# A change to a kernel

A Trainium2 kernel in Tile. Each change is traced through the code before it is run; then its result is given, and at the end why.

## The inputs

From the reference program:

~~~python
kernel_name = 'mk_decoder_postln_d1_seqx_r4_1c490b'
~~~

The reference program's inputs, by name, type and shape:

~~~text
x: float32 [16, 256, 512]
fside_S2_0: float32 [256]
ctx_2048: float32 [16, 256, 512]
L0_attn_w_norm: float32 [512]
L0_attn_W_in: float32 [2576, 512]
L0_attn_w_conv: float32 [1024, 1, 4]
L0_attn_dt_bias: float32 [16]
L0_attn_A_log: float32 [16]
L0_attn_W_h2i: float32 [1024, 16]
L0_attn_W_out: float32 [512, 1024]
L0_xattn_k: float32 [32, 512]
L0_ffn_W: float32 [512, 512]
L0_ffn_b: float32 [512]
L0_ffn_lora_A: float32 [8, 16, 512]
L0_ffn_lora_B: float32 [8, 512, 16]
L0_ffn_gate_w: float32 [8, 512]
L0_ffn_gate_b: float32 [8]
~~~

## The kernel

This version passes the check below.

~~~python
from contextlib import ExitStack
import concourse.bass as bass
import concourse.tile as tile
from concourse import mybir
from concourse.masks import make_identity
from concourse._compat import with_exitstack
F32 = mybir.dt.float32
AF = mybir.ActivationFunctionType
ALU = mybir.AluOpType
AX = mybir.AxisListType
PSUM = bass.MemoryType.PSUM
P = 128
B, S, D = 16, 256, 512
KD = D // P
NTOK = B * S
DI = 1024
NI = DI // P
H1, NST = 16, 16
HT = H1 * NST // P
HH = P // NST
RMS_EPS = 1.1920929e-07
LN_EPS = 1e-05
GT = 512
TT = GT // P
GB = GT // S
NH = 8
HX = S // NH
NL = D // P
NE, R = 8, 16
HP = P // 2
BLOCKS_IN, SWAPPED_IN = (0, 1, 2, 3), (1, 3)
BLOCKS_OUT, SWAPPED_OUT = (1, 0, 3, 2), (2, 3)
PAIRS = ((2, 0), (3, 0), (3, 1), (2, 1), (1, 0), (3, 2))
QUADRANTS = (
    (2, 0, 0), (0, 0, 1), (3, 1, 0), (1, 1, 1),
    (0, 0, 0), (2, 0, 1), (1, 1, 0), (3, 1, 1),
    (3, 0, 0), (1, 0, 1), (2, 1, 0), (0, 1, 1),
)
ER = NE * R
def layer_norm_stats(nc, pool, nhalf, src, tag):
    st = pool.tile([P, 6], F32, tag=f"st_{tag}", name=f"st_{tag}")
    nc.vector.bn_stats(st, src)
    mv = pool.tile([P, 2], F32, tag=f"mv_{tag}", name=f"mv_{tag}")
    nc.vector.bn_aggr(mv, st)
    ve = pool.tile([P, 1], F32, tag=f"ve_{tag}", name=f"ve_{tag}")
    nc.vector.tensor_scalar_add(ve, mv[:, 1:2], LN_EPS)
    rs = pool.tile([P, 1], F32, tag=f"rs_{tag}", name=f"rs_{tag}")
    nc.gpsimd.tensor_tensor(rs, ve, nhalf[:, 0:1], ALU.pow)
    return mv, rs
@with_exitstack
def decoder_kernel(
    ctx: ExitStack,
    tc: tile.TileContext,
    x,
    xT,
    ctxT,
    skip,
    toep,
    w_norm,
    Wxi,
    Wz,
    Wbc,
    WdtT,
    w_conv,
    dt_bias,
    A_log,
    Wh2iT,
    WoutT,
    WffnT,
    b_ffn,
    WglT,
    gate_b,
    loraB,
    out,
):
    nc = tc.nc
    const = ctx.enter_context(tc.tile_pool(name="const", bufs=1))
    ident = const.tile([P, P], F32, name="ident")
    make_identity(nc, ident)
    nhalf = const.tile([P, TT], F32, name="nhalf")
    nc.gpsimd.memset(nhalf, -0.5)
    ctx.enter_context(tc.manual_schedule())
    dram = ctx.enter_context(tc.tile_pool(name="dram", bufs=1, space=bass.MemoryType.DRAM))
    SH = S // P
    first = [dram.tile([B, P, D], F32, name=f"first{i}") for i in range(SH)]
    wp = ctx.enter_context(tc.tile_pool(name="w", bufs=1))
    big = ctx.enter_context(tc.tile_pool(name="big", bufs=2))
    q2 = ctx.enter_context(tc.tile_pool(name="q2", bufs=2))
    q3 = ctx.enter_context(tc.tile_pool(name="q3", bufs=3))
    ps_t = ctx.enter_context(tc.tile_pool(name="ps_t", bufs=2, space=PSUM))
    ps_s = ctx.enter_context(tc.tile_pool(name="ps_s", bufs=2, space=PSUM))
    NQ, BQ = 2, B // 2
    def load_T(h):
        both = big.tile([P, NQ * NL * BQ * NH * NH + 10 * P], F32, tag="big", name="kv")
        kv, T = both[:, 0 : NQ * NL * BQ * NH * NH], both[:, NQ * NL * BQ * NH * NH :]
        T = T.rearrange("p (k l) -> p k l", l=P)
        nc.sync.dma_start(T, toep[h])
        return kv.rearrange("p (q k b j i) -> p q (k b) j i", q=NQ, k=NL, j=NH, i=NH), T
    def load_c(h):
        cT = q3.tile([P, NQ, 6, BQ * NH], F32, tag="cT", name="cT")
        nc.sync.dma_start(cT, ctxT[h])
        return cT
    def load_v(h):
        vn = q3.tile([P, D], F32, tag="vn", name="vn", bufs=1)
        sh, hs = divmod(h, P // NH)
        nc.sync.dma_start(vn, first[sh][:, hs * NH : (hs + 1) * NH, :])
        return vn
    def turned_v(vn):
        tr = ps_t.tile([P, NL, P], F32, tag="tr", name="tr")
        for k, blk in enumerate(BLOCKS_IN):
            nc.tensor.transpose(tr[:, k, :], vn[:, blk * P : (blk + 1) * P], ident)
        vT = q2.tile([P, NQ, NL, BQ * NH], F32, tag="vT", name="vT")
        nc.scalar.copy(
            vT.rearrange("p q k t -> p k q t"), tr.rearrange("p k (q t) -> p k q t", q=NQ)
        )
        return vT
    def products(vT, cT, kv, q):
        full = [P, NL * BQ // 2, NH, NH]
        for k in (0, NL // 2):
            blks = slice(k, k + NL // 2)
            last = nc.vector.tensor_tensor(
                kv[:, q, k * BQ : (k + NL // 2) * BQ],
                vT[:, q, blks].rearrange("p k (b i) -> p (k b) i", i=NH).unsqueeze(2)
                .to_broadcast(full),
                cT[:, q, 1 + k : 1 + k + NL // 2].rearrange("p k (b j) -> p (k b) j", j=NH).unsqueeze(3)
                .to_broadcast(full),
                ALU.mult,
            )
        return last
    with ExitStack() as s1:
        w1 = s1.enter_context(tc.tile_pool(name="w1", bufs=1))
        xp = s1.enter_context(tc.tile_pool(name="x1", bufs=2 * TT))
        p1 = s1.enter_context(tc.tile_pool(name="p1", bufs=1))
        p2 = s1.enter_context(tc.tile_pool(name="p2", bufs=2))
        gp = s1.enter_context(tc.tile_pool(name="gp", bufs=NI))
        ps_mm = s1.enter_context(tc.tile_pool(name="ps_mm", bufs=4, space=PSUM))
        xg = x.rearrange("b (c p) d -> (b c) p d", p=P)
        xTg = xT.rearrange("(k p) n -> p k n", p=P)
        NG = NTOK // GT
        def load_x(g):
            xs = []
            for t in range(TT):
                xt = xp.tile([P, D], F32, tag="xt", name="xt")
                nc.sync.dma_start(xt, xg[g * TT + t])
                xs.append(xt)
            return xs
        xnT = p1.tile([P, KD, GT], F32, name="xnT")
        Xs = {
            "11": xnT[:, 0:2, 0:S],
            "12": xnT[:, 0:2, S:],
            "21": xnT[:, 2:4, 0:S],
            "22": xnT[:, 2:4, S:],
        }
        XT = p1.tile([P, 4, 2, S], F32, name="XT")
        for i in range(4):
            Xs[f"T{i + 1}"] = XT[:, i]
        def load_xT(g, queue):
            queue.dma_start(xnT, xTg[:, :, g * GT : (g + 1) * GT])
        A11, A12, A22, S3, S1, S2, S4 = range(7)
        def token_sums(eng):
            eng.tensor_tensor(Xs["T1"], Xs["12"], Xs["11"], ALU.subtract)
            eng.tensor_tensor(Xs["T2"], Xs["22"], Xs["T1"], ALU.subtract)
            eng.tensor_tensor(Xs["T3"], Xs["22"], Xs["12"], ALU.subtract)
            eng.tensor_tensor(Xs["T4"], Xs["21"], Xs["T2"], ALU.subtract)
        def weight_sums(eng, w, p):
            eng.tensor_tensor(w[:, p, S1], w[:, p, S3], w[:, p, A22], ALU.add)
            eng.tensor_tensor(w[:, p, S2], w[:, p, S1], w[:, p, A11], ALU.subtract)
            eng.tensor_tensor(w[:, p, S3], w[:, p, A11], w[:, p, S3], ALU.subtract)
            eng.tensor_tensor(w[:, p, S4], w[:, p, A12], w[:, p, S2], ALU.subtract)
        xs_next = load_x(0)
        wn = wp.tile([P, KD], F32, name="wn")
        nc.scalar.dma_start(wn, w_norm.rearrange("(k p) -> p k", p=P))
        load_xT(0, nc.scalar)
        w_xi = big.tile([P, NI // 2, 7, 2, P], F32, tag="big", name="w_xi")
        for p in range(NI // 2):
            nc.sync.dma_start(w_xi[:, p, 0:4], Wxi[:, p])
        wc = w1.tile([P, NI, 4], F32, name="wc")
        nc.sync.dma_start(wc, w_conv.rearrange("(c p) o k -> p c (o k)", p=P))
        w_dt = w1.tile([P, KD, 2 * H1], F32, name="w_dt")
        nc.sync.dma_start(w_dt, WdtT.rearrange("(k p) t -> p k t", p=P))
        dtb = w1.tile([P, H1], F32, name="dtb")
        nc.sync.dma_start(dtb, dt_bias.partition_broadcast(P))
        expA = w1.tile([P, H1], F32, name="expA")
        nc.sync.dma_start(expA, A_log.partition_broadcast(P))
        w_z = big.tile([P, NI // 2, 7, 2, P], F32, tag="big", name="w_z")
        for p in range(NI // 2):
            nc.sync.dma_start(w_z[:, p, 0:4], Wz[:, p])
        w_bc = w1.tile([P, 2, 7, 2, P], F32, name="w_bc")
        nc.sync.dma_start(w_bc[:, :, 0:4], Wbc)
        w_h = w1.tile([P, 2, P], F32, name="w_h")
        nc.gpsimd.memset(w_h, 0.0)
        for q in range(4):
            nc.sync.dma_start(
                w_h[32 * q : 32 * q + H1],
                Wh2iT.rearrange("h (cc q i) -> q h cc i", q=4, i=P)[q],
            )
        w_o = w1.tile([P, NI, D], F32, name="w_o")
        nc.sync.dma_start(w_o, WoutT.rearrange("(c p) d -> p c d", p=P))
        xis = [p1.tile([P, GB, S + 3], F32, name=f"xi{i}") for i in range(4)]
        for t in xis:
            nc.gpsimd.memset(t[:, :, 0:3], 0.0)
        mean = w1.tile([P, 2, NST], F32, name="mean")
        nc.gpsimd.memset(mean, 0.0)
        nc.gpsimd.memset(mean[0:64, 0, :], 1.0 / 64)
        nc.gpsimd.memset(mean[64:128, 1, :], 1.0 / 64)
        sel = w1.tile([P, HT, 4, 2 * H1], F32, name="sel")
        nc.gpsimd.memset(sel, 0.0)
        def bank():
            return ps_mm.tile([P, 512], F32, tag="mm", name="mm")
        def product(ps, w, p, a, b, start=False, stop=False, upon=False):
            for kc in range(2):
                nc.tensor.matmul(
                    ps,
                    w[:, p, a, kc, :],
                    Xs[b][:, kc, :],
                    start=start and kc == 0,
                    stop=stop and kc == 1,
                    skip_group_check=upon,
                )
        def first_products(w, p, third):
            al, be = [
                ps_s.tile([P, 512], F32, tag="s", name="s") if third else bank() for _ in range(2)
            ]
            product(al[:, 0:S], w, p, A11, "11", start=True)
            product(al[:, S:], w, p, S2, "T2", stop=True)
            product(be[:, 0:S], w, p, S1, "T1", start=True)
            product(be[:, S:], w, p, S3, "T3", stop=True)
            return al, be
        def first_sums(al, be, to):
            u = p2.tile([P, S], F32, tag="u", name="u", bufs=3)
            nc.scalar.copy(u, al[:, 0:S])
            nc.vector.tensor_tensor(u, u, al[:, S:], ALU.add)
            nc.vector.tensor_tensor(to[3], u, be[:, S:], ALU.add)
            nc.vector.tensor_tensor(to[3], to[3], be[:, 0:S], ALU.add)
            return u
        def last_products(al, be, w, p):
            product(al[:, 0:S], w, p, A12, "21", upon=True)
            product(be[:, 0:S], w, p, S4, "22", upon=True)
            product(be[:, S:], w, p, A22, "T4", upon=True)
        def last_sums(al, be, u, to, func):
            nc.scalar.activation(to[0], al[:, 0:S], func)
            nc.vector.tensor_tensor(to[1], u, be[:, 0:S], ALU.add)
            nc.vector.tensor_tensor(to[2], u, be[:, S:], ALU.add)
        def rms(xs):
            ss = p2.tile([P, TT], F32, tag="ss", name="ss")
            for t in range(TT):
                sq = p2.tile([P, D], F32, tag="acc", name="sq", bufs=6)
                nc.scalar.activation(sq, xs[t], AF.Square, accum_out=ss[:, t : t + 1])
            ms = p2.tile([P, TT], F32, tag="ms", name="ms")
            nc.vector.tensor_scalar(ms, ss, 1.0 / D, RMS_EPS, ALU.mult, ALU.add)
            rstd = p2.tile([P, TT], F32, tag="rstd", name="rstd")
            nc.gpsimd.tensor_tensor(rstd, ms, nhalf, ALU.pow)
            return rstd
        def along_tokens(rstd):
            ps = ps_t.tile([P, GT], F32, tag="tr", name="rt")
            for t in range(TT):
                nc.tensor.matmul(
                    ps[:, t * P : (t + 1) * P],
                    rstd[:, t : t + 1].to_broadcast([P, P]),
                    ident,
                    start=True,
                    stop=True,
                )
            return ps
        def normed(rt):
            for kc in range(KD):
                nc.vector.scalar_tensor_tensor(
                    xnT[:, kc, :], xnT[:, kc, :], wn[:, kc : kc + 1], rt, ALU.mult, ALU.mult
                )
        bcs = [P, TT, H1]
        def dt_heads():
            d32 = ps_t.tile([P, P], F32, tag="tr", name="d32")
            for kc in range(KD):
                for q in range(TT):
                    nc.tensor.matmul(
                        d32[32 * q : 32 * (q + 1), :],
                        w_dt[:, kc, :],
                        xnT[:, kc, q * P : (q + 1) * P],
                        start=(kc == 0),
                        stop=(kc == KD - 1),
                    )
            dsb = p1.tile([P, P], F32, tag="dsb", name="dsb")
            nc.scalar.copy(dsb, d32)
            return dsb
        def widened(src, ht):
            wide = p2.tile([P, TT, HH, NST], F32, tag="wide", name="wide")
            nc.gpsimd.tensor_copy(
                wide,
                src[:, :, ht * HH : (ht + 1) * HH]
                .unsqueeze(3)
                .to_broadcast([P, TT, HH, NST]),
            )
            return wide
        def small(name):
            return p1.tile(bcs, F32, tag=name, name=name)
        def decays(dsb):
            dtok = ps_t.tile([P, TT, 2 * H1], F32, tag="tr", name="dtok")
            nc.tensor.transpose(dtok.rearrange("p t h -> p (t h)"), dsb, ident)
            dt, ab, e = small("dt"), small("ab"), small("e")
            nc.vector.tensor_tensor(
                dt, dtok[:, :, 0:H1], dtb.unsqueeze(1).to_broadcast(bcs), ALU.add
            )
            nc.vector.tensor_scalar(ab, dt, -1.0, None, ALU.mult)
            nc.vector.tensor_tensor(ab, ab, dt, ALU.max)
            nc.scalar.activation(e, ab, AF.Exp, scale=-1.0)
            yield
            u1, lg = small("u1"), small("lg")
            nc.vector.tensor_scalar_add(u1, e, 1.0)
            nc.scalar.activation(lg, u1, AF.Ln)
            yield
            same = small("same")
            nc.vector.tensor_scalar(same, u1, 1.0, None, ALU.is_equal)
            nc.vector.tensor_tensor(lg, lg, same, ALU.add)
            nc.vector.tensor_scalar_add(u1, u1, -1.0)
            nc.vector.tensor_tensor(u1, u1, same, ALU.add)
            nc.vector.reciprocal(u1, u1)
            nc.vector.tensor_tensor(lg, lg, u1, ALU.mult)
            nc.vector.tensor_tensor(lg, lg, e, ALU.mult)
            nc.vector.tensor_scalar(dt, dt, 0.0, None, ALU.max)
            nc.vector.tensor_tensor(dt, dt, lg, ALU.add)
            dA = small("dA")
            nc.vector.tensor_tensor(dA, dt, expA.unsqueeze(1).to_broadcast(bcs), ALU.mult)
            nc.scalar.activation(dA, dA, AF.Exp, scale=-1.0)
            dts[:] = [dt, dA]
            wides[:] = [widened(dt, 0), widened(dA, 0)]
            yield
        dts, wides = [], []
        def spread(wide):
            ps = ps_t.tile([P, GT], F32, tag="tr", name="bc")
            for t in range(TT):
                nc.tensor.transpose(
                    ps[:, t * P : (t + 1) * P],
                    wide[:, t].rearrange("p h n -> p (h n)"),
                    ident,
                )
            return ps
        for ht in range(HT):
            for q in range(4):
                nc.vector.tensor_reduce(
                    sel[:, ht, q, ht * HH : (ht + 1) * HH],
                    ident.rearrange("p (h n) -> p h n", n=NST),
                    AX.X,
                    ALU.add,
                )
        normed(along_tokens(rms(xs_next)))
        weight_sums(nc.gpsimd, w_xi, 0)
        token_sums(nc.vector)
        weight_sums(nc.gpsimd, w_xi, 1)
        nc.scalar.activation(expA, expA, AF.Exp)
        for p in range(NI // 2):
            weight_sums(nc.gpsimd, w_z, p)
        for p in range(2):
            weight_sums(nc.gpsimd, w_bc, p)
        def with_identity(w):
            for k, blk in enumerate(BLOCKS_OUT):
                own = w[:, k, blk * P : (blk + 1) * P]
                if blk in SWAPPED_OUT:
                    for a, b in ((0, HP), (HP, 0)):
                        half = own[:, a : a + HP]
                        nc.vector.tensor_tensor(half, half, ident[:, b : b + HP], ALU.add)
                else:
                    nc.vector.tensor_tensor(own, own, ident, ALU.add)
        def centred(w, cols):
            ps = ps_t.tile([P, 512], F32, tag="tr", name="mw")
            for kc in range(KD):
                nc.tensor.matmul(
                    ps[:, 0:cols], share, w[:, kc, :], start=(kc == 0), stop=(kc == KD - 1)
                )
            for kc in range(KD):
                nc.vector.tensor_tensor(w[:, kc, :], w[:, kc, :], ps[:, 0:cols], ALU.subtract)
        heads = {}
        for g in range(NG):
            xs = xs_next
            more = g + 1 < NG
            if more:
                xs_next = load_x(g + 1)
            else:
                cTs = [load_c(0), load_c(1)]
            accs, zs, silus = [], [], []
            def places(kind, p):
                if kind == "x":
                    two = [t[:, :, 3:] for t in (xis[2 * p % 4], xis[2 * p % 4 + 1])]
                    return [t[:, b, :] for t in two for b in range(GB)]
                if kind == "z":
                    two = [gp.tile([P, GT], F32, tag="zs", name="zs") for _ in range(2)]
                    zs.extend(two)
                else:
                    two = [p2.tile([P, GT], F32, tag=kind, name=kind) for _ in range(2)]
                    (Bs if kind == "b" else Cs).extend(two)
                return [t[:, b * S : (b + 1) * S] for t in two for b in range(GB)]
            Bs, Cs = [], []
            def mixed(c):
                xi = xis[c % 4]
                acc = p2.tile([P, GB, S], F32, tag="acc", name="acc", bufs=6)
                nc.vector.tensor_scalar(acc, xi[:, :, 3:], wc[:, c, 3:4], None, ALU.mult)
                for k in range(2, -1, -1):
                    nc.vector.scalar_tensor_tensor(
                        acc, xi[:, :, k : k + S], wc[:, c, k : k + 1], acc, ALU.mult, ALU.add
                    )
                accs.append(acc)
                silus.append(acc)
            def head_means(ht):
                xm = ps_t.tile([P, GT], F32, tag="tr", name="xm")
                for q in range(4):
                    nc.tensor.matmul(
                        xm[32 * q : 32 * (q + 1), :],
                        mean.rearrange("p h n -> p (h n)"),
                        accs[4 * ht + q].rearrange("p b s -> p (b s)"),
                        start=True,
                        stop=True,
                    )
                m = p2.tile([P, GT], F32, tag="acc", name="m", bufs=6)
                nc.scalar.copy(m, xm)
                return m
            def states(ht, m, dtS, dAS):
                nc.vector.tensor_tensor(m, m, dtS, ALU.mult)
                nc.vector.tensor_tensor(Bs[ht], Bs[ht], m, ALU.mult)
                for b in range(GB):
                    one = Bs[ht][:, b * S : (b + 1) * S]
                    nc.vector.tensor_tensor_scan(
                        one, dAS[:, b * S : (b + 1) * S], one, 0.0, ALU.mult, ALU.add
                    )
            def outputs(ht):
                nc.vector.tensor_tensor(Bs[ht], Bs[ht], Cs[ht], ALU.mult)
            kinds = {"x": w_xi, "z": w_z, "b": w_bc, "c": w_bc}
            order = [("x", 0), ("z", 0), ("x", 1), ("x", 2), ("z", 1), ("x", 3)]
            if g == 0:
                order = [("x", 0), ("x", 1), ("z", 0), ("x", 2), ("z", 1), ("x", 3)]
            order += [("b", 0), ("c", 1), ("z", 2), ("z", 3)]
            before = None
            def finish_products():
                kind, p, al, be, u, to = before
                last_products(al, be, kinds[kind], p)
            def finish_sums():
                kind, p, al, be, u, to = before
                last_sums(al, be, u, to, AF.Silu if kind == "z" else AF.Copy)
                ready, silus[:] = silus[:], []
                for acc in ready:
                    nc.scalar.activation(acc, acc, AF.Silu)
                if kind == "x":
                    mixed(2 * p)
                    mixed(2 * p + 1)
                if kind == "z":
                    nc.scalar.activation(to[1], to[1], AF.Silu)
                    nc.scalar.activation(zs[2 * p + 1], zs[2 * p + 1], AF.Silu)
            for i, (kind, p) in enumerate(order):
                if g == 1 and i == 2:
                    with_identity(w_f)
                if g == 1 and i in (5, 6):
                    centred(*((w_f, D), (w_gl, NE + ER))[i - 5])
                if i == 6:
                    ms = [head_means(0)]
                if i == 7:
                    spreads = [spread(w) for w in wides]
                    wides = [widened(d, 1) for d in dts]
                al, be = first_products(kinds[kind], p, i % 3 == 0)
                if i == 8:
                    ms.append(head_means(1))
                    dtS = spread(wides[0])
                if i == 9:
                    yps = ps_t.tile([P, GT], F32, tag="tr", name="yps")
                    for ht in range(HT):
                        nc.tensor.matmul(
                            yps,
                            sel[:, ht].rearrange("p q h -> p (q h)"),
                            Bs[ht],
                            start=(ht == 0),
                            stop=(ht == HT - 1),
                        )
                if before is not None:
                    finish_products()
                if i == 8:
                    dAS = spread(wides[1])
                to = places(kind, p)
                u = first_sums(al, be, to)
                if i == 9:
                    yT = p2.tile([P, GT], F32, tag="wide", name="yT")
                    nc.scalar.copy(yT, yps)
                if before is not None:
                    finish_sums()
                if i == 7:
                    states(0, ms[0], *spreads)
                if i == 8:
                    outputs(0)
                    states(1, ms[1], dtS, dAS)
                    outputs(1)
                    if more:
                        rstd = rms(xs_next)
                before = (kind, p, al, be, u, to)
                if g == 0 and i < 2:
                    weight_sums(nc.vector, w_xi, 2 + i)
                if g == 0:
                    if i == 1:
                        parts = decays(dt_heads())
                    if 1 <= i <= 3:
                        next(parts)
            def spread_heads(cc):
                pss = []
                for q in range(4):
                    ps = bank()
                    nc.tensor.matmul(
                        ps,
                        w_h[32 * q : 32 * (q + 1), cc, :],
                        yT[32 * q : 32 * (q + 1), :],
                        start=True,
                        stop=True,
                    )
                    pss.append(ps)
                return pss
            def gated(cc, pss):
                for q in range(4):
                    z = zs[4 * cc + q]
                    nc.vector.tensor_tensor(z, z, pss[q], ALU.mult)
            pss = spread_heads(0)
            finish_products()
            gated(0, pss)
            finish_sums()
            gated(1, spread_heads(1))
            if more:
                load_xT(g + 1, nc.sync)
            for n, t in enumerate(range(TT) if more else (0, 2, 1, 3)):
                ps = bank()
                for c in range(NI):
                    nc.tensor.matmul(
                        ps,
                        zs[c][:, t * P : (t + 1) * P],
                        w_o[:, c, :],
                        start=(c == 0),
                        stop=(c == NI - 1),
                    )
                    if not more and n == 3 and c == 3:
                        heads["vT"] = turned_v(heads["vn"].pop(0))
                        heads["vn"] = [load_v(1)]
                if not more and n == 3:
                    for q in range(NQ):
                        products(heads["vT"], cTs[0], kvs[0][0], q)
                if more and n == 1:
                    parts = decays(dt_heads())
                r = xs[t]
                nc.vector.scalar_tensor_tensor(r, r, 2.0, ps, ALU.mult, ALU.add)
                mv, rs = layer_norm_stats(nc, p2, nhalf, r, "a")
                nc.vector.tensor_scalar(r, r, mv[:, 0:1], rs, ALU.subtract, ALU.mult)
                bi, sh = divmod(g * TT + t, SH)
                nc.sync.dma_start(first[sh][bi], r)
                if more and n == 0:
                    normed(along_tokens(rstd))
                    token_sums(nc.gpsimd)
                if more and n > 0:
                    next(parts)
                if not more and n == 1:
                    heads["vn"] = [load_v(0)]
                    kvs = [load_T(0), load_T(1)]
                if g == 0 and n == 0:
                    skip_bc = wp.tile([P, S], F32, name="skip_bc")
                    nc.sync.dma_start(skip_bc, skip.partition_broadcast(P))
                    w_gl = wp.tile([P, KD, NE + ER], F32, name="w_gl")
                    nc.sync.dma_start(w_gl, WglT.rearrange("(k p) e -> p k e", p=P))
                    w_f = wp.tile([P, KD, D], F32, name="w_f")
                    nc.sync.dma_start(w_f, WffnT.rearrange("(k p) o -> p k o", p=P))
                    w_lb = wp.tile([ER, D], F32, name="w_lb")
                    nc.sync.dma_start(w_lb, loraB)
                    b_bc = wp.tile([P, D], F32, name="b_bc")
                    nc.sync.dma_start(b_bc, b_ffn.partition_broadcast(P))
                    gb_bc = wp.tile([P, NE], F32, name="gb_bc")
                    nc.sync.dma_start(gb_bc, gate_b.partition_broadcast(P))
                    tri = wp.tile([P, NE, NE], F32, name="tri")
                    nc.gpsimd.memset(tri, 0.0)
                    for e in range(1, NE):
                        nc.gpsimd.memset(tri[:, e, 0:e], 1.0)
                    share = wp.tile([P, P], F32, name="share")
                    nc.gpsimd.memset(share, 1.0 / D)
    with ExitStack() as s2:
        p2 = s2.enter_context(tc.tile_pool(name="r2", bufs=2, reuse_waits="tile"))
        ps_y = s2.enter_context(
            tc.tile_pool(name="ps_y", bufs=1, space=PSUM, reuse_waits="tile")
        )
        full = [P, NQ * NL * BQ, NH]
        def skip_sums(h, kv):
            sk = p2.tile(full, F32, tag="sk", name="sk")
            own = kv.rearrange("p q k j i -> p (q k) (j i)")[:, :, 0 : NH * NH : NH + 1]
            nc.gpsimd.tensor_tensor(
                sk,
                own,
                skip_bc[:, h * NH : (h + 1) * NH].unsqueeze(1).to_broadcast(full),
                ALU.mult,
            )
            return sk
        def skip_sum(sk):
            ws = p2.tile([P, NQ, NL * BQ], F32, tag="ws", name="ws")
            nc.vector.tensor_reduce(ws.rearrange("p q k -> p (q k)"), sk, AX.X, ALU.add)
            return ws
        def skip_term(cT, ws, behind):
            t = p2.tile([P, NQ, NL * BQ, NH], F32, tag="sk", name="t")
            shape = [P, NQ, NL * BQ, NH]
            ins = nc.gpsimd.tensor_tensor(
                t,
                cT[:, :, 1 : 1 + NL].rearrange("p q k (b j) -> p q (k b) j", j=NH),
                ws.unsqueeze(3).to_broadcast(shape),
                ALU.mult,
            )
            if behind is not None:
                wait_for(ins, behind)
            return t.rearrange("p q (k b) j -> p q k (b j)", k=NL)
        def with_residual(t, vT):
            o = p2.tile([P, NQ, NL, BQ * NH], F32, tag="o", name="o")
            nc.gpsimd.tensor_tensor(o[:, :, 1:3], t[:, :, 0::3], vT[:, :, 0::3], ALU.add)
            for a, b in ((0, HP), (HP, 0)):
                nc.gpsimd.tensor_tensor(
                    o[b : b + HP, :, 0::3],
                    t[a : a + HP, :, 1:3],
                    vT[a : a + HP, :, 1:3],
                    ALU.add,
                )
            return o
        def wait_for(ins, other):
            tc.add_manual_dep(
                ins.ins,
                other.ins.name,
                mybir.DependencyInfo(
                    mybir.DependencyClass.Sync, mybir.DependencyReason.DATA
                ),
                reason="order",
            )
        def new_y():
            return [
                ps_y.tile([P, 2, BQ * NH * NH], F32, tag=f"y{i}", name=f"y{i}") for i in range(2)
            ]
        def bank_of(y, lb):
            n = BLOCKS_OUT.index(lb)
            return y[n // 2][:, n % 2, :]
        def moving(kv, q, mb):
            k = BLOCKS_IN.index(mb)
            return kv[:, q, k * BQ : (k + 1) * BQ].rearrange("p b j i -> p (b j i)")
        def convolve(y, kv, T, q, between=None):
            begun = set()
            def full(n, stop):
                lb, mb = PAIRS[n]
                ins = nc.tensor.matmul(
                    bank_of(y, lb),
                    T[:, n, :],
                    moving(kv, q, mb),
                    start=lb not in begun,
                    stop=stop,
                    skip_group_check=True,
                )
                begun.add(lb)
                return ins
            def quadrant(lb, r, c):
                rows, cols = slice(r * HP, (r + 1) * HP), slice(c * HP, (c + 1) * HP)
                start = lb not in begun and (lb, c) not in begun
                begun.add((lb, c))
                return nc.tensor.matmul(
                    bank_of(y, lb)[cols],
                    T[rows, len(PAIRS) + lb, cols],
                    moving(kv, q, lb)[rows],
                    start=start,
                    stop=False,
                    skip_group_check=True,
                )
            for n in range(len(PAIRS)):
                if n == 3 and between is not None:
                    between()
                full(n, n >= len(PAIRS) - 2)
            begin = [quadrant(*e) for e in QUADRANTS[:4]]
            one = p2.tile([P, 1], F32, tag="one", name="one")
            seen = nc.scalar.copy(one, nhalf[:, 0:1])
            for ins in begin:
                wait_for(seen, ins)
            for e in QUADRANTS[4:8]:
                quadrant(*e)
            for e in QUADRANTS[8:]:
                wait_for(quadrant(*e), seen)
        def contract(y, cT, red, q):
            prs = []
            for i in (1, 0):
                pr = p2.tile([P, P, NH], F32, tag="pr", name="pr")
                nc.vector.tensor_tensor(
                    pr.rearrange("p (k b j) i -> p k b j i", k=2, j=NH),
                    y[i].rearrange("p k (b j i) -> p k b j i", j=NH, i=NH),
                    cT[:, q, 4 * i : 4 * i + 2].rearrange("p k (b i) -> p k b i", i=NH)
                    .unsqueeze(3).to_broadcast([P, 2, BQ, NH, NH]),
                    ALU.mult,
                )
                prs.append((i, pr))
            for i, pr in prs:
                nc.vector.tensor_reduce(
                    red[:, q, 2 * i : 2 * i + 2, :].rearrange("p k t -> p (k t)"),
                    pr,
                    AX.X,
                    ALU.add,
                )
        def centred_squares(src, total, tag, between=None):
            nm = p2.tile([P, 1], F32, tag=f"nm_{tag}", name=f"nm_{tag}")
            nc.gpsimd.tensor_scalar(nm, total, -1.0 / D, None, ALU.mult)
            if between is not None:
                between()
            sq = p2.tile([P, D], F32, tag="sq", name="sq")
            var = p2.tile([P, 1], F32, tag=f"var_{tag}", name=f"var_{tag}")
            nc.scalar.activation(sq, src, AF.Square, bias=nm, accum_out=var)
            rs = p2.tile([P, 1], F32, tag=f"rs_{tag}", name=f"rs_{tag}")
            nc.gpsimd.tensor_scalar(var, var, 1.0 / D, LN_EPS, ALU.mult, ALU.add)
            nc.gpsimd.tensor_tensor(rs, var, nhalf[:, 0:1], ALU.pow)
            return nm, rs
        def transposed(src):
            tr = ps_t.tile([P, KD, P], F32, tag="tr", name="tr")
            for kc in range(KD):
                nc.tensor.transpose(tr[:, kc, :], src[kc], ident)
            return tr
        def gates(gl, rs):
            lg = p2.tile([P, NE], F32, tag="lg", name="lg")
            nc.vector.scalar_tensor_tensor(lg, gl[:, 0:NE], rs, gb_bc, ALU.mult, ALU.add)
            nm = p2.tile([P, 1], F32, tag="nm", name="nm")
            nc.vector.tensor_reduce(nm, lg, AX.X, ALU.max, negate=True)
            ex = p2.tile([P, NE], F32, tag="ex", name="ex")
            nc.scalar.activation(ex, lg, AF.Exp, bias=nm)
            sq = [P, NE, NE]
            own = lg.unsqueeze(2).to_broadcast(sq)
            other = lg.unsqueeze(1).to_broadcast(sq)
            cmp = p2.tile([P, NE, 2, NE], F32, tag="cmp", name="cmp")
            nc.vector.tensor_tensor(cmp[:, :, 1, :], other, own, ALU.is_equal)
            nc.vector.tensor_tensor(cmp[:, :, 0, :], other, own, ALU.is_gt)
            nc.vector.tensor_tensor(cmp[:, :, 1, :], cmp[:, :, 1, :], tri, ALU.mult)
            rank = p2.tile([P, NE], F32, tag="rank", name="rank")
            nc.vector.tensor_reduce(rank, cmp, AX.XY, ALU.add)
            den = p2.tile([P, 1], F32, tag="den", name="den")
            nc.vector.scalar_tensor_tensor(
                ex, rank, 1.5, ex, ALU.is_lt, ALU.mult, accum_out=den
            )
            nc.vector.reciprocal(den, den)
            xa = p2.tile([P, NE, R], F32, tag="xa", name="xa")
            nc.vector.scalar_tensor_tensor(
                xa,
                gl[:, NE:].rearrange("p (e r) -> p e r", r=R),
                den,
                ex.unsqueeze(2).to_broadcast([P, NE, R]),
                ALU.mult,
                ALU.mult,
            )
            return xa
        def finish(h, base, rs):
            x3 = p2.tile([P, D], F32, tag="x3", name="x3")
            total = p2.tile([P, 1], F32, tag="sum_c", name="sum_c")
            nc.vector.scalar_tensor_tensor(
                x3, base, rs, b_bc, ALU.mult, ALU.add, accum_out=total
            )
            nm, rs = centred_squares(x3, total, "c")
            nb = p2.tile([P, 1], F32, tag="nb", name="nb")
            nc.gpsimd.tensor_tensor(nb, nm, rs, ALU.mult)
            return h, x3, nb, rs
        def store(h, x3, nb, rs):
            res = p2.tile([P, D], F32, tag="res", name="res")
            nc.scalar.activation(res, x3, AF.Identity, bias=nb, scale=rs)
            nc.sync.dma_start(out[h * P : (h + 1) * P, :], res)
        vT_next, vns = heads["vT"], heads["vn"]
        sk_next = skip_sums(0, kvs[0][0])
        vT_after = turned_v(vns.pop(0))
        vns.append(load_v(2))
        cTs.append(load_c(2))
        def centre(o_l, between):
            tr = transposed([o_l[:, lc, :] for lc in range(NL)])
            src = tr.rearrange("p c l -> p (c l)")
            sq = p2.tile([P, D], F32, tag="sq", name="sq")
            total = p2.tile([P, 1], F32, tag="sum_b", name="sum_b")
            nc.scalar.activation(sq, src, AF.Identity, accum_out=total)
            return centred_squares(src, total, "b", between)[1]
        last, done = None, None
        for h in range(HX + 1):
            on, nxt, ff = h < HX, h + 1 < HX, last is not None
            if ff:
                o_f, red_f, y_f, cT_f = last
                contract(y_f, cT_f, red_f, 1)
                o_l = p2.tile([P, NL, P], F32, tag="ol", name="ol")
                nc.vector.tensor_tensor(
                    o_l.rearrange("p k (q t) -> p k q t", q=NQ),
                    o_f.rearrange("p q k t -> p k q t"),
                    red_f.rearrange("p q k t -> p k q t"),
                    ALU.add,
                )
            ready = finish(*done) if done is not None else None
            if on:
                (kv, T), cT, vT = kvs.pop(0), cTs.pop(0), vT_next
                red = p2.tile([P, NQ, NL, BQ * NH], F32, tag="red", name="red")
                y = new_y()
                convolve(y, kv, T, 0)
                ws = skip_sum(sk_next)
            behind = None
            if nxt:
                kv_n, cT_n, vT_next = kvs[0][0], cTs[0], vT_after
                behind = products(vT_next, cT_n, kv_n, 0)
            skips = []
            def skip():
                if on:
                    skips.append(skip_term(cT, ws, behind))
            if on:
                contract(y, cT, red, 0)
            if ff:
                rs = centre(o_l, skip)
            else:
                skip()
            if on:
                o = with_residual(skips[0], vT)
            if ff:
                gl = ps_s.tile([P, NE + ER], F32, tag="s", name="gl")
                for kc in range(KD):
                    nc.tensor.matmul(
                        gl, o_l[:, kc, :], w_gl[:, kc, :], start=(kc == 0), stop=(kc == KD - 1)
                    )
                base = ps_s.tile([P, D], F32, tag="s", name="base")
                for kc in range(KD):
                    nc.tensor.matmul(
                        base, o_l[:, kc, :], w_f[:, kc, :], start=(kc == 0), stop=False
                    )
                xa = gates(gl, rs)
            if ready is not None:
                store(*ready)
            if nxt:
                products(vT_next, cT_n, kv_n, 1)
                sk_next = skip_sums(h + 1, kv_n)
            turned = []
            def turn():
                if ff:
                    xat = ps_s.tile([ER, P], F32, tag="s", name="xat")
                    nc.tensor.transpose(xat, xa.rearrange("p e r -> p (e r)"), ident)
                    xaT = p2.tile([ER, P], F32, tag="xaT", name="xaT")
                    nc.scalar.copy(xaT, xat)
                    turned.append(xaT)
            if on:
                y = new_y()
                convolve(y, kv, T, 1, turn)
            else:
                turn()
            if ff:
                nc.tensor.matmul(base, turned[0], w_lb, start=False, stop=True)
                done = (h - 1, base, rs)
            if h + 2 < HX:
                vT_after = turned_v(vns.pop(0))
                kvs.append(load_T(h + 2))
                if h + 3 < HX:
                    vns.append(load_v(h + 3))
                    cTs.append(load_c(h + 3))
            last = (o, red, y, cT) if on else None
        store(*finish(*done))
def kernel(**inputs):
    import numpy as np
    import concourse.bacc as bacc
    from concourse.bass_utils import run_bass_kernel_spmd
    a = {n: np.asarray(v) for n, v in inputs.items()}
    k = a["L0_xattn_k"]
    def places(blk, swapped):
        return blk * P + (np.arange(P) + (HP if blk in swapped else 0)) % P
    kpad = np.zeros((HX, P + D), k.dtype)
    kpad[:, P:] = k
    lags = np.stack(
        [
            places(lb, SWAPPED_OUT)[None, :] - places(mb, SWAPPED_IN)[:, None]
            for lb, mb in PAIRS + tuple((i, i) for i in range(NL))
        ],
        axis=1,
    )
    toep = kpad[:, np.where(lags < 0, 0, lags + P)]
    order_in = np.concatenate([places(i, SWAPPED_IN) for i in range(NL)])
    rows_out = np.concatenate([places(i, SWAPPED_OUT) for i in BLOCKS_OUT])
    ctx = a["ctx_2048"].reshape(2, B // 2, HX, NH, D)
    blocks = [places(i, SWAPPED_IN) for i in BLOCKS_IN]
    blocks = [places(1, SWAPPED_OUT)] + blocks + [places(2, SWAPPED_OUT)]
    ctxT = np.stack([ctx[..., i] for i in blocks]).transpose(3, 5, 1, 0, 2, 4)
    W_in = a["L0_attn_W_in"]
    def pairs(w):
        w = w.reshape(-1, 2, P, 2, 2, P).transpose(5, 0, 1, 3, 4, 2)
        return np.stack([w[:, :, 0, 0], w[:, :, 0, 1], w[:, :, 1, 1], w[:, :, 1, 0]], axis=2)
    lora_A = a["L0_ffn_lora_A"].reshape(ER, D)
    given = {
        "x": a["x"][..., order_in],
        "xT": a["x"].reshape(NTOK, D).T,
        "ctxT": ctxT.reshape(HX, P, 2, 6, B // 2 * NH),
        "skip": a["fside_S2_0"],
        "toep": toep,
        "w_norm": a["L0_attn_w_norm"],
        "Wxi": pairs(W_in[DI : 2 * DI]),
        "Wz": pairs(W_in[0:DI]),
        "Wbc": pairs(W_in[2 * DI + H1 :]),
        "WdtT": W_in[2 * DI : 2 * DI + 2 * H1].T,
        "w_conv": a["L0_attn_w_conv"],
        "dt_bias": a["L0_attn_dt_bias"],
        "A_log": a["L0_attn_A_log"],
        "Wh2iT": a["L0_attn_W_h2i"].T,
        "WoutT": a["L0_attn_W_out"].T[:, order_in],
        "WffnT": a["L0_ffn_W"].T[rows_out],
        "b_ffn": a["L0_ffn_b"],
        "WglT": np.concatenate([a["L0_ffn_gate_w"], lora_A], axis=0).T[rows_out],
        "gate_b": a["L0_ffn_gate_b"],
        "loraB": a["L0_ffn_lora_B"].transpose(0, 2, 1).reshape(ER, D),
    }
    nc = bacc.Bacc("TRN2", target_bir_lowering=False, num_devices=1)
    arrays, args = {}, []
    for name, v in given.items():
        v = np.ascontiguousarray(v)
        arrays[f"in_{name}"] = v
        args.append(
            nc.dram_tensor(f"in_{name}", v.shape, mybir.dt.from_np(v.dtype), kind="ExternalInput").ap()
        )
    args.append(nc.dram_tensor("out_0", (NTOK, D), F32, kind="ExternalOutput").ap())
    with tile.TileContext(nc) as tc:
        decoder_kernel(tc, *args)
    r = run_bass_kernel_spmd(nc, [arrays], core_ids=[0])
    got = r.results[0]["out_0"].reshape(HX, B, NH, D)
    return np.ascontiguousarray(got.transpose(1, 0, 2, 3)).reshape(B, S, D)
~~~

## The check

Each version is built for the chip and then run in the instruction-level simulator with its race detector on. The run must end, and the outputs must be finite and agree with the reference within bounds. A version can fail by a data race, a semaphore race, a deadlock, NaN or inf, wrong values, a read of memory that it has not written, or a refusal by the build. The simulator fills memory that was never written with NaN and refuses most reads of bytes that still belong to an earlier tile. Tile gives a tile its slot at its first write; tiles of one tag take their slots in the order in which the code first writes them, while other ready work may be reordered; a deadlock over slots is found when the kernel is built.

## Change 1, to the kernel above

~~~diff
--- before.py
+++ after.py
@@ -670,25 +670,24 @@
                 quadrant(*e)
             for e in QUADRANTS[8:]:
                 wait_for(quadrant(*e), seen)
+        def multiplied(y, cT, q, i):
+            pr = p2.tile([P, P, NH], F32, tag="pr", name="pr")
+            nc.vector.tensor_tensor(
+                pr.rearrange("p (k b j) i -> p k b j i", k=2, j=NH),
+                y[i].rearrange("p k (b j i) -> p k b j i", j=NH, i=NH),
+                cT[:, q, 4 * i : 4 * i + 2].rearrange("p k (b i) -> p k b i", i=NH)
+                .unsqueeze(3).to_broadcast([P, 2, BQ, NH, NH]),
+                ALU.mult,
+            )
+            return pr
+        def reduced(pr, red, q, i):
+            nc.vector.tensor_reduce(
+                red[:, q, 2 * i : 2 * i + 2, :].rearrange("p k t -> p (k t)"), pr, AX.X, ALU.add
+            )
         def contract(y, cT, red, q):
-            prs = []
-            for i in (1, 0):
-                pr = p2.tile([P, P, NH], F32, tag="pr", name="pr")
-                nc.vector.tensor_tensor(
-                    pr.rearrange("p (k b j) i -> p k b j i", k=2, j=NH),
-                    y[i].rearrange("p k (b j i) -> p k b j i", j=NH, i=NH),
-                    cT[:, q, 4 * i : 4 * i + 2].rearrange("p k (b i) -> p k b i", i=NH)
-                    .unsqueeze(3).to_broadcast([P, 2, BQ, NH, NH]),
-                    ALU.mult,
-                )
-                prs.append((i, pr))
-            for i, pr in prs:
-                nc.vector.tensor_reduce(
-                    red[:, q, 2 * i : 2 * i + 2, :].rearrange("p k t -> p (k t)"),
-                    pr,
-                    AX.X,
-                    ALU.add,
-                )
+            prs = [multiplied(y, cT, q, i) for i in (1, 0)]
+            for i, pr in zip((1, 0), prs):
+                reduced(pr, red, q, i)
         def centred_squares(src, total, tag, between=None):
             nm = p2.tile([P, 1], F32, tag=f"nm_{tag}", name=f"nm_{tag}")
             nc.gpsimd.tensor_scalar(nm, total, -1.0 / D, None, ALU.mult)
@@ -763,9 +762,15 @@
             total = p2.tile([P, 1], F32, tag="sum_b", name="sum_b")
             nc.scalar.activation(sq, src, AF.Identity, accum_out=total)
             return centred_squares(src, total, "b", between)[1]
+        def turned_gates(xa):
+            xat = ps_s.tile([ER, P], F32, tag="s", name="xat")
+            nc.tensor.transpose(xat, xa.rearrange("p e r -> p (e r)"), ident)
+            xaT = p2.tile([ER, P], F32, tag="xaT", name="xaT")
+            nc.scalar.copy(xaT, xat)
+            return xaT
         last, done = None, None
-        for h in range(HX + 1):
-            on, nxt, ff = h < HX, h + 1 < HX, last is not None
+        for h in range(HX):
+            nxt, ff = h + 1 < HX, last is not None
             if ff:
                 o_f, red_f, y_f, cT_f = last
                 contract(y_f, cT_f, red_f, 1)
@@ -777,28 +782,24 @@
                     ALU.add,
                 )
             ready = finish(*done) if done is not None else None
-            if on:
-                (kv, T), cT, vT = kvs.pop(0), cTs.pop(0), vT_next
-                red = p2.tile([P, NQ, NL, BQ * NH], F32, tag="red", name="red")
-                y = new_y()
-                convolve(y, kv, T, 0)
-                ws = skip_sum(sk_next)
+            (kv, T), cT, vT = kvs.pop(0), cTs.pop(0), vT_next
+            red = p2.tile([P, NQ, NL, BQ * NH], F32, tag="red", name="red")
+            y = new_y()
+            convolve(y, kv, T, 0)
+            ws = skip_sum(sk_next)
             behind = None
             if nxt:
                 kv_n, cT_n, vT_next = kvs[0][0], cTs[0], vT_after
                 behind = products(vT_next, cT_n, kv_n, 0)
             skips = []
             def skip():
-                if on:
-                    skips.append(skip_term(cT, ws, behind))
-            if on:
-                contract(y, cT, red, 0)
+                skips.append(skip_term(cT, ws, behind))
+            contract(y, cT, red, 0)
             if ff:
                 rs = centre(o_l, skip)
             else:
                 skip()
-            if on:
-                o = with_residual(skips[0], vT)
+            o = with_residual(skips[0], vT)
             if ff:
                 gl = ps_s.tile([P, NE + ER], F32, tag="s", name="gl")
                 for kc in range(KD):
@@ -819,16 +820,9 @@
             turned = []
             def turn():
                 if ff:
-                    xat = ps_s.tile([ER, P], F32, tag="s", name="xat")
-                    nc.tensor.transpose(xat, xa.rearrange("p e r -> p (e r)"), ident)
-                    xaT = p2.tile([ER, P], F32, tag="xaT", name="xaT")
-                    nc.scalar.copy(xaT, xat)
-                    turned.append(xaT)
-            if on:
-                y = new_y()
-                convolve(y, kv, T, 1, turn)
-            else:
-                turn()
+                    turned.append(turned_gates(xa))
+            y = new_y()
+            convolve(y, kv, T, 1, turn)
             if ff:
                 nc.tensor.matmul(base, turned[0], w_lb, start=False, stop=True)
                 done = (h - 1, base, rs)
@@ -838,8 +832,46 @@
                 if h + 3 < HX:
                     vns.append(load_v(h + 3))
                     cTs.append(load_c(h + 3))
-            last = (o, red, y, cT) if on else None
-        store(*finish(*done))
+            last = (o, red, y, cT)
+        o_f, red_f, y_f, cT_f = last
+        o_l = p2.tile([P, NL, P], F32, tag="ol", name="ol")
+        o_l = o_l.rearrange("p k (q t) -> p k q t", q=NQ)
+        def sum_of(q, ks):
+            nc.vector.tensor_tensor(
+                o_l[:, ks, q, :], o_f[:, q, ks, :], red_f[:, q, ks, :], ALU.add
+            )
+        sum_of(0, slice(0, NL))
+        tr = ps_t.tile([P, KD, P], F32, tag="tr", name="tr")
+        gl = ps_s.tile([P, NE + ER], F32, tag="s", name="gl")
+        base = ps_s.tile([P, D], F32, tag="s", name="base")
+        for i in (1, 0):
+            pr = multiplied(y_f, cT_f, 1, i)
+            reduced(pr, red_f, 1, i)
+            ks = slice(2 * i, 2 * i + 2)
+            sum_of(1, ks)
+            own = [(kc, o_l[:, kc].rearrange("p q t -> p (q t)")) for kc in (2 * i, 2 * i + 1)]
+            for kc, src in own:
+                nc.tensor.transpose(tr[:, kc, :], src, ident)
+            for ps, w in ((gl, w_gl), (base, w_f)):
+                for kc, src in own:
+                    nc.tensor.matmul(
+                        ps,
+                        src,
+                        w[:, kc, :],
+                        start=(kc == 2),
+                        stop=(ps is gl and kc == 1),
+                        skip_group_check=True,
+                    )
+        _, rs = layer_norm_stats(nc, p2, nhalf, tr.rearrange("p c l -> p (c l)"), "b")
+        ready = finish(*done)
+        xaT = turned_gates(gates(gl, rs))
+        store(*ready)
+        nc.tensor.matmul(base, xaT, w_lb, start=False, stop=True, skip_group_check=True)
+        x3 = p2.tile([P, D], F32, tag="x3", name="x3")
+        nc.vector.scalar_tensor_tensor(x3, base, rs, b_bc, ALU.mult, ALU.add)
+        mv, rs = layer_norm_stats(nc, p2, nhalf, x3, "c")
+        nc.vector.tensor_scalar(x3, x3, mv[:, 0:1], rs, ALU.subtract, ALU.mult)
+        nc.sync.dma_start(out[(HX - 1) * P : HX * P, :], x3)
 def kernel(**inputs):
     import numpy as np
     import concourse.bacc as bacc
~~~

### Trace

**Step 1. The hunks in order.**
- Hunk 1: `contract` is split into `multiplied` and `reduced`. It touches tag `pr`, the `y` banks and `red`.
- Hunk 2: `turned_gates` is lifted out of `turn`. It touches tags `s` (ps_s) and `xaT`. The loop becomes `range(HX)`.
- Hunk 3: the `on` tests are dropped from the loop body.
- Hunk 4: `turn` calls `turned_gates`, and `convolve(y, kv, T, 1, turn)` is unconditional.
- Hunk 5: a straight-line tail replaces trip h = 8 and the last `store(*finish(*done))`. It touches `ol`, `tr` (ps_t), two `s` tiles plus `xat`, `pr`, `red`, tags `st_b`, `mv_b`, `ve_b`, `rs_b` and the `_c` ones, `x3`, and the last 128 rows of `out`.

**Step 2. Does the split contract compute the same thing?** `prs = [multiplied(y, cT, q, i) for i in (1, 0)]` first writes two `pr` tiles, i = 1 then i = 0. `zip((1, 0), prs)` reduces them in that order with the same slices. `pr` has 2 slots and both tiles are live, as in the old body. The instruction stream is identical.

**Step 3. Does the loop lose anything for h = 0..7?** There `on` was always true. At h = 0, `ff` is false, so `skip()` runs directly and `turn` adds nothing. At h = 3 every call keeps its place. At h = 7, `nxt` is false, so `behind` is None, and trip 6's head is finished: `done = (h - 1, base, rs)` becomes (6, base, rs). `last` holds head 7. The tail must then finish head 6 and do the rest of head 7, and it does contain both.

**Step 4. Names and shapes in the tail.** `o_l` becomes [P, 4, 2, 64]. `o_l[:, ks, q, :]` with ks = 2:4 is [P, 2, 64], and so are `o_f[:, q, ks, :]` and `red_f[:, q, ks, :]`. `sum_of(0, slice(0, NL))` reads `red_f` for q = 0, written by `contract(y, cT, red, 0)` in trip 7. For q = 1, `reduced(pr, red_f, 1, i)` writes blocks 2i and 2i+1 before `sum_of(1, ks)` reads them. The transposed source `o_l[:, kc]` is 128 wide, and both its q halves are written by then. No unwritten read appears here.

**Step 5. PSUM flags.** The i = 1 trip runs first, so kc goes 2, 3, 0, 1. `start=(kc == 2)` is on the first matmul of `gl` and of `base`, each in its own bank, and the rest accumulate. The PSUM page of the Trainium skill says that a `first_mm` matmul clears bits over its whole bank. `tr`, `gl` and `base` are separate tiles padded to a bank each, so neither sum is disturbed. The `w_lb` matmul has start False and adds onto `base`. Arithmetically this is sound.

**Step 6. Statistics.** `layer_norm_stats(..., "b")` reads 512 fp32 values of `tr` on VectorE, which may read PSUM, and the pow on gpsimd reads SBUF only. `w_f` and `w_gl` were centred in stage one, so only `rs` is needed. The final normalise matches (x3 − mean)·rs. Tag `rs_b` has two slots: head 6's `rs` and the new one, both of which may be live. Tag `x3` likewise holds two tiles. These fit.

**Step 7. Slots of tag `s`, bufs 2.** Which tiles hold them on entry to the tail? In trip 7 the first writes run `gl`, `base`, `xat`. `xat` can take only the slot of `gl`, once `gates` has read it, because `base` stays live. After trip 7, `xat` is released by the scalar copy in `turned_gates`. `base` of head 6 is not released: its reader is the `scalar_tensor_tensor` in `finish(*done)`. One slot is free and one is held.

The tail first writes `gl` at i = 1, kc = 2, and that takes the free slot. Next it first writes `base` at i = 1, kc = 2. Both slots are now occupied: head 6's `base`, and `gl`, which lives until `gates(gl, rs)`. In the old trip 8, `ready = finish(*done)` stood ahead of `gl` and `base`, so head 6's slot was freed first. Here it stands after the loop and after `layer_norm_stats`.

**Step 8. Can another engine free the slot while TensorE waits?** A first write ahead of the old tile's last reader in the text is not fatal by itself. The passing code has `cTs.append(load_c(h + 3))` at the end of trip h, while `cT` of h is read at h + 1 by `contract(y_f, cT_f, red_f, 1)`. There the sync queue waits and VectorE goes on. So the question is whether VectorE can reach the freeing read.

TensorE in written order: transposes kc 2, 3; `gl` kc 2, 3; `base` kc 2 (waiting for a slot); `base` kc 3; then, for i = 0, transposes kc 0, 1 and the rest.

VectorE in written order: `sum_of(0)`; multiply, reduce and sum for i = 1; the same for i = 0; `bn_stats` on `tr`, which reads all four blocks and so needs transposes kc 0 and 1; then `bn_aggr`, the add, and only then `finish`'s read of head 6's `base`.

The chain is: `base` kc 2 waits for `finish`'s read; that read stands behind `bn_stats` on VectorE; `bn_stats` waits for transposes kc 0, 1; those stand behind `base` kc 2 on TensorE. It closes on itself.

The alternative, freeing `gl` instead, needs `gates(gl, rs)`, whose `gl` also requires kc 0, 1 behind the same matmul and whose `rs` comes from `bn_stats`. That is no way out.

**Step 9. Might reordering break the cycle?** The read in `finish` has all its data after trip 7, so a scheduler free to pull it ahead of `bn_stats` would escape. The code enters `tc.manual_schedule()` before both stages, and its name and use suggest that each engine keeps the written order. How that mode orders work is not printed, and the Trainium skill does not say. This is the one remaining doubt.

**Step 10. The remaining places, briefly.** `xat` after `gates` takes `gl`'s slot, as in the loop. `ps_t` needs only one new slot for `tr`. The final DMA writes rows 896..1023 (+128 per head index) of `out` as `(HX - 1) * P : HX * P`, with HX = 32; the head indices named 6, 7 and 8 above should therefore read 30, 31 and 32, since S // NH = 32. The slot argument is the same for those trips. `done` is (30, …) and its rows are disjoint from the last store.

**Step 11. Weighing.** Arithmetic, shapes and flags look sound. The first fault met is the three-live-tiles demand on two `s` slots, closed into a cycle by the order of `bn_stats` before `finish`. In written order it holds on every timing, and the build would be expected to report it as a deadlock. A pass would require the scheduler to leave the written order, for example by moving `finish` ahead of `bn_stats`.

Verdict before the run: it deadlocks (chance of passing: 20 in 100).

### Result

The version deadlocked.

~~~text
DeadlockException: Deadlock detected!
Tile base_9369 (needed by I-9378, InstMatmult from kernel.py::857) is waiting for a slot of tag 's' of pool 'ps_s' (bufs=2); all of that tag's slots are held by base_9313, gl_9368.
If the tiles on a line above must be live at the same time, raise bufs= for their tag or give some of them another tag.
  line 935, in kernel: with tile.TileContext(nc) as tc:
~~~

## Trying a fix

Steps 7 and 8 found this fault: base_9369 is the tail's `base`, whose first write I-9378 waits; base_9313 is head 30's, gl_9368 the tail's `gl`. The misplaced line is `ready = finish(*done)`; a repair must put its read ahead of `bn_stats` on VectorE.

~~~diff
--- before.py
+++ after.py
@@ -842,4 +842,5 @@
             )
         sum_of(0, slice(0, NL))
+        ready = finish(*done)
         tr = ps_t.tile([P, KD, P], F32, tag="tr", name="tr")
         gl = ps_s.tile([P, NE + ER], F32, tag="s", name="gl")
@@ -864,5 +865,4 @@
                     )
         _, rs = layer_norm_stats(nc, p2, nhalf, tr.rearrange("p c l -> p (c l)"), "b")
-        ready = finish(*done)
         xaT = turned_gates(gates(gl, rs))
         store(*ready)
~~~

The read of head 30's `base` needs only the `w_lb` matmul of trip 31, which TensorE issues before the tail. That slot is then free for the new `base`, and `xat` takes the slot of `gl` after `gates`. Tags `x3` and `rs_c` still hold two live tiles in two slots. The split sums, the PSUM flags and `bn_stats` over `tr` have not yet been run, so a hidden second fault is possible but unlikely. Chance of passing: 90 in 100.

The patched version passed the check.

The run confirms that the moved `finish(*done)` breaks the cycle, and the check found no second fault; the patched version was not run on a chip. It cures the fault and keeps the whole change. Head 30's read now precedes the tail's `multiplied`. Swapping the `finish` and `layer_norm_stats` lines also looks open. That a repair "must put its read ahead of `bn_stats`" is too strict: with the transposes of kc 0 and 1 issued ahead of the first `base` matmul, `bn_stats` would not need that matmul, and VectorE could go on to the read in `finish`. That order was not run. "needs only the `w_lb` matmul" is false: the read also takes head 30's `rs`.

## Why change 1 failed

The rule that decides the case: where each engine keeps its written order, a first write may wait for a slot only if, of the tiles that hold the slots of its tag, at least one has a last use that does not itself stand, on its own engine, behind work that needs the waiting instruction. It follows from the two slots of `ps_s` and from each engine keeping its written order, which is likely under `tc.manual_schedule()`. Before the change, `finish(*done)` preceded `gl` and `base` in every trip with a `done`.

On a chip. The build stops while the instructions are being ordered, so no program exists and nothing reaches a chip.

The trace in hindsight. Steps 7 and 8 decided it and hold, once their trip 7 and head 6 are read as 31 and 30. Step 3 is false: "for h = 0..7" should be 0..31, since `HX = S // NH` is 256 / 8 = 32; "At h = 7, `nxt` is false" holds at h = 31, and `done` is then (30, base, rs). Step 1's "trip h = 8" is h = 32. Step 10 corrects the head indices, but its "rows 896..1023 (+128 per head index)" is false: `(HX - 1) * P : HX * P` is rows 3968..4095. None of these touches the slot argument. The escape that step 9 left open, a scheduler pulling `finish` forward, did not occur. The patched version's pass bears out what steps 2, 5 and 6 found sound in the split, the PSUM flags and the statistics.

To carry over. When a change moves the final reader of a tile past later first writes of its tag, as this peeled last trip does, count the live tiles of its tag at each first write, and check that the reader does not stand on its engine behind work that needs the blocked instruction.
